# A change to a kernel

A Trainium2 kernel in raw Bass. Each change is traced through the code before it is run; then its result is given, and at the end why.

## The inputs

From the reference program:

~~~python
kernel_name = 'mk_conv_seq_d2_conv_nchw256_8c8d96'
~~~

The reference program's inputs, by name, type and shape:

~~~text
x: float32 [4, 256, 64, 64]
L0_conv_w1: float32 [128, 256, 7, 7]
L0_conv_b1: float32 [128]
L0_conv_w2: float32 [49, 128, 1, 1]
L0_conv_b2: float32 [49]
L1_conv_w1: float32 [64, 256, 1, 1]
L1_conv_g1: float32 [64]
L1_conv_b1: float32 [64]
L1_conv_w2: float32 [64, 64, 3, 3]
L1_conv_g2: float32 [64]
L1_conv_b2: float32 [64]
L1_conv_w3: float32 [256, 64, 1, 1]
L1_conv_g3: float32 [256]
L1_conv_b3: float32 [256]
~~~

## The kernel

This version passes the check below. Parts that the changes do not touch are left out, as marked.

~~~python
from contextlib import ExitStack
import numpy as np
import concourse.bass as bass
from concourse import mybir
F32 = mybir.dt.float32
F32R = mybir.dt.float32r
ALU = mybir.AluOpType
ACT = mybir.ActivationFunctionType
AX_X = mybir.AxisListType.X
P = 128
B, C, H, W = 4, 256, 64, 64
CB = C // P
K = 7
KK = K * K
KP = KK + 1
MID0 = 128
SH, SW = H // 2, W // 2
SPX = SH * SW
HALF = SPX // 2
HR = SH // 2
PAD = K // 2
NT = SH // 4
MID1 = 64
STEPS = 4 * B
# ... lines 25 to 27 left out
PAIRS = 2 * B
XC = W + 2 * PAD + 2
XLEN = SH * XC + 6
NF = K * KP
BANK = 10 * KP
JN = SW // 4 + 1
SIG = 4 * JN * 16
TWO, ONE, MINUS, HALF1, MHALF, ZERO, INF = range(7)
TAPS = {TWO: (0, 1), ONE: (2, 3), MINUS: (4, 5), HALF1: (6, 7), MHALF: (8, 9), ZERO: (10, 11), INF: (12,)}
NW = 13
DIRECT = {0: 10, 3: 12, 4: 11}
# ... lines 39 to 50 left out
BANKS = {TWO: 0, ONE: 1, MINUS: 2, HALF1: 1, MHALF: 0, ZERO: 2, INF: 1}
CHUNKS = len(ORDER)
NCHUNK = PAIRS * CHUNKS
RING = 5
XBUFS = 3
TBUFS = 2
SLOTS = CHUNKS // 2
LAG = 3
HALVES = 2 * PAIRS + LAG + 1
PXB = 12 * SW
TSTRIDE = PXB + 4
PXSTRIDE = 2 * NT * TSTRIDE - 4
BANDS = P * (PXSTRIDE + 4)
WIN = 10
# ... lines 65 to 68 left out
def chunk_of(k):
    s, c = divmod(k, CHUNKS)
    return s, ORDER[c][0], ORDER[c][1]
def chunk_at(s, point, cb):
    return CHUNKS * s + ORDER.index((point, cb))
BY_POOL = (ONE, MINUS)
# ... lines 75 to 81 stand in the diff
    y1_dram = nc.dram_tensor("y1_dram", (STEPS, MID1, SPX), F32, kind="Internal").ap()
    top = ExitStack()
    with top:
        def sem(name):
            return top.enter_context(nc.semaphore(name))
        def sb(stack, name, shape, dt=F32):
            return stack.enter_context(nc.sbuf_tensor(name, shape, dt))
        ps = top.enter_context(nc.psum_tensor("ps", [P, 8, 512], F32))
# ... lines 90 to 95 stand in the diff
        bn = sb(top, "bn", [P, 8])
        l0 = ExitStack()
        w_hi = sb(l0, "w_hi", [P, CB, NW, NF], F32R)
        w_lo = sb(l0, "w_lo", [P, CB, NW, NF], F32R)
        ring = sb(l0, "ring", [P, RING, 2, SIG], F32R)
        xbuf = sb(l0, "xbuf", [P, XBUFS, XLEN])
        pairs2 = sb(l0, "pairs2", [P, 4 * 8 * JN * 4])
# ... lines 103 to 109 stand in the diff
        edge = sb(l0r, "edge", [P, 8])
        inside = sb(l0r, "inside", [P, 4, K])
        smx = sb(l0r, "smx", [P, 2, 16])
        w2T = sb(l0r, "w2T", [P, KP])
        l0a = ExitStack()
        w1raw = sb(l0a, "w1raw", [P, CB, P, KK])
        wf = sb(l0a, "wf", [P, K, NF])
# ... lines 117 to 127 left out
        xT_hi = sb(l0b, "xT_hi", [P, 4, C], F32R)
        xT_lo = sb(l0b, "xT_lo", [P, 4, C], F32R)
        band_hi = sb(l0b, "band_hi", [P, 4, WIN, SW], F32R)
        band_lo = sb(l0b, "band_lo", [P, 4, WIN, SW], F32R)
        x1 = sb(l0b, "x1", [P, CB, HALF])
        x1_hi = sb(l0b, "x1_hi", [P, CB, HALF], F32R)
        x1_lo = sb(l0b, "x1_lo", [P, CB, HALF], F32R)
        y1 = sb(l0b, "y1", [MID1, 2, HALF])
        logit = sb(l0b, "logit", [P, 4, BANK])
        me = sb(l0b, "me", [P, BANK])
        mo = sb(l0b, "mo", [P, BANK])
        probs = sb(l0b, "probs", [P, 4, 4, KK])
# ... lines 140 to 153 left out
        scale = sb(l1, "scale", [P, 4])
# ... lines 155 to 165 left out
        zeroed, consts, masked = sem("zeroed"), sem("consts"), sem("masked")
        small_loaded, bn_loaded, w1_loaded = sem("small_loaded"), sem("bn_loaded"), [sem("w1_loaded0"), sem("w1_loaded1")]
        bands_zero, edge_done = sem("bands_zero"), sem("edge_done")
        prep_pe, prep_dve = sem("prep_pe"), sem("prep_dve")
        weff_done, whi_done, wf_done, wlo_done = sem("weff_done"), sem("whi_done"), sem("wf_done"), sem("wlo_done")
        v1_hi_done, v1_lo_done = sem("v1_hi_done"), sem("v1_lo_done")
        wmade, wsum_hi_done, wsum_lo_done = sem("wmade"), sem("wsum_hi_done"), sem("wsum_lo_done")
        x_loaded = [sem(f"x_loaded{i}") for i in range(XBUFS)]
        pads_done, a_done, b_done, c_done = sem("pads_done"), sem("a_done"), sem("b_done"), sem("c_done")
        sig_dve, sig_pool, sig_step = sem("sig_dve"), sem("sig_pool"), sem("sig_step")
# ... lines 176 to 182 stand in the diff
        xt_done, xT_hi_done, xT_lo_done = sem("xt_done"), sem("xT_hi_done"), sem("xT_lo_done")
        unit_done, x1_hi_done, x1_done, x1_lo_done = sem("unit_done"), sem("x1_hi_done"), sem("x1_done"), sem("x1_lo_done")
        y_done, yhalf_done, y1_done = sem("y_done"), sem("yhalf_done"), sem("y1_done")
        y1_stat = sem("y1_stat")
        x1_stored, y1_stored = [sem("x1_stored0"), sem("x1_stored1")], sem("y1_stored")
# ... lines 188 to 198 left out
        def schedule(q):
            conv = q // 2 if q < 2 * PAIRS else None
            first = SLOTS * q
            image = q - LAG if 0 <= q - LAG < STEPS else None
            tail = q - LAG - 1 if 0 <= q - LAG - 1 < STEPS else None
            coming = q - LAG + 1 if 0 <= q - LAG + 1 < STEPS else None
            soft = q // 2 - 1 if q % 2 == 0 and 0 <= q // 2 - 1 < PAIRS else None
            return conv, first, image, tail, coming, soft
# ... lines 207 to 213 left out
        def xflat(i):
            return xbuf[:, i % XBUFS, :]
# ... lines 216 to 219 left out
        def comb(s, i):
            return COMBOS * s + i + 1
# ... lines 222 to 225 left out
        def band_rows(t):
            lo, hi = band_cols(t)
            return slice((lo - SW) // SW, (hi - SW) // SW)
        def window_of(cols):
            return cols.rearrange("p (r f j) -> p r j f", f=4, j=8)
        def by_fours(tile):
            return tile.rearrange("p r (j f) -> p r j f", f=4)
        def wait_slot(eng, g, t):
            if t >= 4:
# ... lines 235 to 240 stand in the diff
            return y[64 * a:64 * a + 64, i, :].rearrange("p (r c) -> p r c", c=SW)
        def store_out(sp, u):
# ... lines 243 to 255 left out
        def _(sp):
# ... lines 257 to 303 left out
            def spill(s, first):
                sp.wait_ge(comb_done, comb(s, C_ZERO - 1 if first == 1 else C_INF))
                if s:
                    sp.wait_ge(add_done, 2 * s)
                cols = slice(1, 3) if first == 1 else slice(0, 4, 3)
                sp.dma_start(up[0:P - 2, cols, :], logit[2:P, cols, 0:3 * KP]).then_inc(spilled, 16)
                sp.dma_start(dn[2:P, cols, :], logit[0:P - 2, cols, BANK - 3 * KP:BANK]).then_inc(spilled, 16)
# ... lines 311 to 320 left out
            def load_raw(g, h):
# ... lines 322 to 326 left out
                src = bass.AP(tensor=bands.tensor, offset=(8 * h + g % 2) * TSTRIDE,
# ... lines 328 to 333 left out
            def store_y(g):
                sp.wait_ge(y1_done, 2 * g + 2)
                sp.dma_start(y1_dram[g], y1[:, :, :].rearrange("m h e -> m (h e)")).then_inc(y1_stored, 16)
            def load_y(i, last):
                n, a, b = i // 4, (i // 2) % 2, i % 2
                sp.wait_ge(y1_stored, 16 * (i + 1))
# ... lines 340 to 349 stand in the diff
                    load_xq(image, 2)
                if q % 2 == 1 and conv is not None:
                    load_x(2 * conv + XBUFS)
                if tail is not None:
                    store_y(tail)
# ... lines 355 to 400 left out
        def _(pool):
            for t in (ident[:, :], gavg[:, :], up[:, :, :], dn[:, :, :], w2T[:, KK:KP], b2row[:, KK:KP]):
# ... lines 403 to 412 stand in the diff
                    pool.wait_ge(masked, i)
                pool.affine_select(out=t, in_=t, compare_op=ALU.not_equal, fill=value, base=off, pattern=[[-1, P]],
                                   channel_multiplier=1).then_inc(masked, 1)
            pool.wait_ge(masked, len(puts))
            pool.memset(wide[:, :, :, :], 0.0).then_inc(zeroed, 1)
            def signal(k):
                s, point, cb = chunk_of(k)
                if point not in BY_POOL:
                    return
                pool.wait_ge(b_done, 2 * s + cb + 1)
                if k >= TBUFS:
                    pool.wait_ge(sig_lo_done, k - TBUFS + 1)
                two = pairs2.rearrange("p (m t b) -> p m t b", t=2, b=2)
                pool.tensor_tensor(whole[:, k % TBUFS, :].rearrange("p (m b) -> p m b", b=2), two[:, :, 1, :], two[:, :, 0, :],
                                   ALU.add if point == ONE else ALU.subtract).then_inc(sig_pool, 1)
            def sig_lo(k):
                pool.wait_ge(sig_hi_done, k + 1)
                pool.tensor_tensor(split(k, 1), positions(whole[:, k % TBUFS, :], 0, 2), split(k, 0).bitcast(F32), ALU.subtract
# ... lines 431 to 438 stand in the diff
                    return
                pool.wait_ge(sig_dve, signals(chunk_at(s, INF, cb)))
                pool.memset(xflat(i)[:, 0:2 * PAD], 0.0).then_inc(pads_done, 1)
                pool.memset(xflat(i)[:, XC - 2:XC - 2 + (SH - 1) * XC].rearrange("p (r c) -> p r c", c=XC)[:, :, 0:8], 0.0).then_inc(pads_done, 1)
                pool.memset(xflat(i)[:, SH * XC - 2:XLEN], 0.0).then_inc(pads_done, 1)
            def filter_lo(i):
                cb, j = divmod(i, len(WHOLES))
                pool.wait_ge(wsum_hi_done, i + 1)
# ... lines 447 to 466 stand in the diff
                slot(k)
            pool.wait_ge(chunk_done, NCHUNK)
            pool.wait_ge(sig_lo_done, NCHUNK)
# ... lines 470 to 481 left out
        def _(act):
            def copy(dst, src):
                return act.activation(dst, src, ACT.Copy)
# ... lines 485 to 491 stand in the diff
                    act.wait_ge(chunk_done, k - RING + 1)
                copy(split(k, 0), positions(whole[:, k % TBUFS, :], 0, 2)).then_inc(sig_hi_done, 1)
            def whole_hi(i):
                cb, j = divmod(i, len(WHOLES))
                act.wait_ge(wmade, MADE[6] * cb + WHOLE_AT[j])
                copy(w_hi[:, cb, WHOLES[j], :], wsum[:, i % 3, :]).then_inc(wsum_hi_done, 1)
            for i in range(CB * K):
# ... lines 499 to 514 stand in the diff
            def x_out(g, h):
                act.wait_ge(unit_done, len(UNITS) * g + (5 if h == 0 else 10))
                if h == 1:
                    act.wait_ge(y_done, 2 * g + 1)
                elif g:
                    act.wait_ge(y_done, 2 * g)
                for cb in range(CB):
                    copy(x1_hi[:, cb, :], psX[cb]).then_inc(x1_hi_done, 1)
                if h == 1:
                    act.wait_ge(x1_stored[0], 16 * (g + 1))
                elif g:
                    act.wait_ge(x1_stored[1], 16 * g)
                for cb in range(CB):
                    copy(x1[:, cb, :], psX[cb]).then_inc(x1_done, 1)
# ... lines 529 to 580 stand in the diff
                for a in range(2):
                    rows = slice(64 * a, 64 * a + 64)
                    for dst, ty in v2_blocks(v2_hi)[3 * a:3 * a + 3]:
                        copy(dst, v2_of(rows, ty)).then_inc(v_hi_done, 1)
                    copy(v3_hi[rows, a, :], psR[1][rows, C:2 * C]).then_inc(v_hi_done, 1)
# ... lines 586 to 628 left out
        def _(pe):
# ... lines 630 to 639 left out
            pe.wait_ge(prep_dve, 2)
            pe.matmul(psB[:, 0:KP], b1bc[:, :], w2T[:, :], start=True, stop=False)
            pe.matmul(psB[:, 0:KP], ones[:, :], b2row[:, :], start=False, stop=True).then_inc(prep_pe, 1)
            for i in range(CB * K):
# ... lines 644 to 655 stand in the diff
                s, point, cb = chunk_of(k)
                taps = TAPS[point]
                if part == 0:
                    if k in (0, 3):
                        pe.wait_ge(wlo_done, len(DIRECT) * (cb + 1))
                        pe.wait_ge(wsum_hi_done, len(WHOLES) * (cb + 1))
                        pe.wait_ge(wsum_lo_done, len(WHOLES) * (cb + 1))
                    pe.wait_ge(sig_lo_done, k + 1)
# ... lines 664 to 672 stand in the diff
                    at = 16 * (JN * rho + q)
                    hi, lo = (ring[:, k % RING, i, at:at + P] for i in range(2))
                    w = taps[q]
                    mm = mm3(ps[:, BANKS[point], KP * rho:KP * rho + NF], hi, lo, w_hi[:, cb, w, :], w_lo[:, cb, w, :],
                             (cb, q, rho) == (0, 0, 0), (cb, q, rho) == (CB - 1, len(taps) - 1, 3), skip_group_check=True)
                if part == 1:
                    mm.then_inc(chunk_done, 1)
            def band_T(g, t):
# ... lines 681 to 708 stand in the diff
                lo, hi = window(h, t)
                win = slice(lo - (4 * t - PAD), hi - (4 * t - PAD))
                for cb in range(CB):
                    cols = slice(cb * P, (cb + 1) * P)
                    mm = mm3(psX[cb][:, (lo - HR * h) * SW:(hi - HR * h) * SW],
                             xT_hi[:, t % 4, cols], xT_lo[:, t % 4, cols],
                             band_hi[:, t % 4, win, :], band_lo[:, t % 4, win, :],
                             first, t == TILES[h][-1], skip_group_check=True)
# ... lines 717 to 727 stand in the diff
                conv, first, image, tail, coming, soft = schedule(q)
                for part in range(2 * SLOTS + 1):
# ... lines 730 to 760 stand in the diff
                pe.wait_ge(v_loaded, 16 * 4)
                pe.wait_ge(comb_done, COMBOS * PAIRS)
                for k in range(2):
                    for t in range(6 - 3 * k):
                        mm = pe.transpose(psR[k][:, t * MID1:(t + 1) * MID1], v2raw[:, :, 6 * k + t::9],
                                          ident[0:MID1, 0:MID1])
                    if k == 1:
                        for cb in range(CB):
                            mm = pe.transpose(psR[1][:, C + cb * P:C + (cb + 1) * P], v3raw[:, cb, :, :], ident[:, :])
# ... lines 770 to 819 left out
        @block.vector
# ... lines 821 to 827 stand in the diff
                dve.tensor_reduce(edge[:, i:i + 1], cols, AX_X, ALU.add).then_inc(edge_done, 1)
            dve.wait_ge(edge_done, 6)
            dve.tensor_tensor(edge[:, 0:2], edge[:, 0:2], edge[:, 4:6], ALU.add).then_inc(edge_done, 1)
# ... lines 831 to 842 left out
            dve.tensor_copy(w2T[:, 0:KK], psU[:, 0:KK]).then_inc(prep_dve, 1)
            dve.wait_ge(v1_hi_done, 2)
            for kb in range(CB):
# ... lines 846 to 852 stand in the diff
                    dve.wait_ge(wmade, counted[0])
                dve.scalar_tensor_tensor(out=out, in0=a, scalar=factor, in1=b, op0=ALU.mult, op1=ALU.add).then_inc(wmade, 1)
# ... lines 855 to 865 left out
            def signal(k):
                s, point, cb = chunk_of(k)
                i = 2 * s + cb
                if point in BY_POOL:
                    return
                if k >= TBUFS:
                    dve.wait_ge(sig_lo_done, k - TBUFS + 1)
                dst = whole[:, k % TBUFS, :].rearrange("p (m b) -> p m b", b=2)
                at = [every_fourth(xflat(i), t) for t in range(6)]
                def make(factor, a, b, done):
                    dve.scalar_tensor_tensor(out=dst, in0=a, scalar=factor, in1=b, op0=ALU.mult, op1=ALU.add).then_inc(done, 1)
                if point == TWO:
                    dve.wait_ge(x_loaded[i % XBUFS], 16 * (i // XBUFS + 1))
                    if i >= XBUFS:
                        dve.wait_ge(pads_done, 3 * (i - XBUFS + 1))
                    make(-1.25, at[3], at[5], sig_step)
# ... lines 882 to 888 stand in the diff
                s, cb = divmod(i, 2)
                dve.wait_ge(sig_dve, signals(chunk_at(s, TWO, cb)))
                n = 2 * (SH * XC // 2 + 2)
                flat = xflat(i)
# ... lines 893 to 900 left out
            def signal_slot(k):
                k += RING - 1
                if 0 <= k < NCHUNK:
                    signal(k)
                    s, point, cb = chunk_of(k)
                    if point == TWO:
                        ab_of(2 * s + cb)
            for i in range(CB * K):
                cb, v = divmod(i, K)
                if v in DIRECT:
# ... lines 911 to 920 stand in the diff
                    signal_slot(-1)
# ... lines 922 to 953 stand in the diff
                dve.wait_ge(comb_done, COMBOS * (s + 1))
                for i, (t, r0) in enumerate(((up, 4), (dn, 3))):
                    part = logit[:, :, r0 * KP:(r0 + 3) * KP]
# ... lines 957 to 966 left out
            def softmax_end(s):
                dve.wait_ge(exp_done, s + 1)
                m = smx.rearrange("p i (w r) -> p i w r", r=4)
                dve.tensor_reduce(m[:, 0], probs[:, :, :, :], AX_X, ALU.add).then_inc(norm_done, 1)
# ... lines 971 to 1043 stand in the diff
                    rows = slice(64 * a, 64 * a + 64)
                    for k in range(3 * a, 3 * a + 3):
                        (lo, ty), (hi, _) = v2_blocks(v2_lo)[k], v2_blocks(v2_hi)[k]
                        minus(lo, v2_of(rows, ty), hi.bitcast(F32)).then_inc(v_lo_done, 1)
# ... lines 1048 to 1117 left out
def kernel(**inputs):
# ... lines 1119 to 1122 left out
    for name in _INS:
        a = np.ascontiguousarray(inputs[name])
        arrays[f"in_{name}"] = a
        args.append(nc.dram_tensor(f"in_{name}", a.shape, mybir.dt.from_np(a.dtype), kind="ExternalInput").ap())
    args.append(nc.dram_tensor("out_0", (B, C, H, W), F32, kind="ExternalOutput").ap())
# ... lines 1128 to 1130 left out
~~~

## The check

Each version is built for the chip and then run in the instruction-level simulator with its race detector on. The run must end, and the outputs must be finite and agree with the reference within bounds. A version can fail by a data race, a semaphore race, a deadlock, NaN or inf, wrong values, a read of memory that it has not written, or a refusal by the build. The simulator fills memory that was never written with NaN and refuses most reads of bytes that still belong to an earlier tile. The race detector takes semaphore waits and drains, with what follows from them, as order. Queue order serves between TensorE's matmuls and transposes, except in the row-tile case below; on another engine it does not order a compute instruction's write after an earlier compute instruction's read, whatever the distance. It also counts as data races, when nothing orders them, two engines on one PSUM bank and 32-partition quadrant, reads included; two matmuls from different row tiles of one tiling mode into one bank and quadrant; and two Pool instructions in which different Q7 cores both read or both write the same 16 partitions, the cores being counted from each operand's start partition. A wait on an engine's compute instruction covers its earlier compute instructions. Most reads of SBUF or PSUM bytes last written under another tensor's name are refused, padding included.

## Change 1, to the kernel above

~~~diff
--- before.py
+++ after.py
@@ -75,7 +75,7 @@
 def signals(k):
     mine = chunk_of(k)[1] in BY_POOL
     return sum((chunk_of(i)[1] in BY_POOL) == mine for i in range(k + 1))
-(C_ONE, C_BIAS, C_SUM, C_DIFF, C_TWO), C_HALF, C_MHALF, C_ZERO, C_INF, COMBOS = range(5), 8, 12, 16, 17, 18
+(C_ONE, C_SUM, C_DIFF, C_TWO), C_EVEN, C_ODD, C_HALF, C_ZERO, C_INF, COMBOS = range(4), 7, 8, 9, 13, 14, 15
 def build(nc, x, w1, b1, w2, b2, v1, g1, c1, v2, g2, c2, v3, g3, c3, out):
     bands = nc.dram_tensor("bands", (BANDS,), F32, kind="Internal").ap()
     x1_dram = nc.dram_tensor("x1_dram", (STEPS, CB, P, SPX), F32, kind="Internal").ap()
@@ -90,6 +90,7 @@
         psR = [ps[:, 0, :], ps[:, 1, :]]
         psX = [ps[:, 3, :], ps[:, 4, :]]
         psXT, psB, psU = ps[:, 5, :], ps[:, 6, :], ps[:, 7, :]
+        psW = [ps[:, 3, :], ps[:, 4, :], ps[:, 7, :], ps[:, 6, :]]
         ident = sb(top, "ident", [P, P])
         gavg = sb(top, "gavg", [P, P])
         stats1 = sb(top, "stats1", [MID1, 2 * STEPS, 6])
@@ -103,7 +104,7 @@
         whole = sb(l0, "whole", [P, TBUFS, SIG])
         l0r = ExitStack()
         v1pack = sb(l0r, "v1pack", [P, CB, P], F32R)
-        bias = sb(l0r, "bias", [P, KP])
+        bias = sb(l0r, "bias", [P, BANK])
         wide = sb(l0r, "wide", [P, 4, 4, K * SW])
         up = sb(l0r, "up", [P, 4, 3 * KP])
         dn = sb(l0r, "dn", [P, 4, 3 * KP])
@@ -176,7 +177,7 @@
         sig_hi_done, sig_lo_done, chunk_done = sem("sig_hi_done"), sem("sig_lo_done"), sem("chunk_done")
         comb_done, spilled, add_done = sem("comb_done"), sem("spilled"), sem("add_done")
         max_done, sub_done, exp_done = sem("max_done"), sem("sub_done"), sem("exp_done")
-        norm_done, probs_done = sem("norm_done"), sem("probs_done")
+        norm_done, probs_done, half_done = sem("norm_done"), sem("probs_done"), sem("half_done")
         scattered, raw_loaded = sem("scattered"), [sem("raw_loaded0"), sem("raw_loaded1")]
         bt_done, band_hi_done, band_lo_done = sem("bt_done"), sem("band_hi_done"), sem("band_lo_done")
         xq_loaded = [sem("xq_loaded0"), sem("xq_loaded1")]
@@ -235,6 +236,29 @@
                 eng.wait_ge(unit_done, len(UNITS) * g + last_unit(t - 4) + 1)
             elif g:
                 eng.wait_ge(unit_done, len(UNITS) * (g - 1) + last_unit(t + 4) + 1)
+        turns = []
+        for q in range(HALVES):
+            conv, first, image, tail, coming, soft = schedule(q)
+            for kind, of, i in (("band", image, 0), ("x", image, 0), ("band", image, 1), ("band", image, 2),
+                                ("proj", tail, 1), ("x", image, 1), ("band", image, 3), ("band", image, 4),
+                                ("x", image, 2), ("band", image, 5), ("band", image, 6), ("x", image, 3),
+                                ("band", image, 7), ("proj", image, 0)):
+                if of is not None:
+                    turns.append((kind, of, i))
+        turn_of = {t: n for n, t in enumerate(turns)}
+        def turn_bank(kind, g, i):
+            return ps[:, 5 + turn_of[kind, g, i] % 3, :]
+        def take_bank(eng, kind, g, i):
+            n = turn_of[kind, g, i]
+            if n >= 3:
+                before, gb, ib = turns[n - 3]
+                if before == "band":
+                    eng.wait_ge(band_lo_done, NT * gb + ib + 1)
+                elif before == "x":
+                    eng.wait_ge(xT_lo_done, 4 * gb + ib + 1)
+                else:
+                    eng.wait_ge(y1_done, 2 * gb + ib + 1)
+            return turn_bank(kind, g, i)
         def h1_part(h1, i, a):
             return h1[64 * a:64 * a + 64, i // 2, i % 2, a:a + SH, 1:SW + 1]
         def y_part(i, a):
@@ -340,10 +364,10 @@
                 sp.dma_start(y[64 * a:64 * a + 64, 2 * n + b, :], y1_dram[i]).then_inc(y_loaded[last], 16)
             def half(q):
                 conv, first, image, tail, coming, soft = schedule(q)
+                if soft is not None:
+                    spill(soft, 0)
                 if tail is not None:
                     store_x1(tail, 1)
-                if soft is not None:
-                    spill(soft, 0)
                 if q == 2 * PAIRS:
                     load_v()
                 if image is not None:
@@ -403,10 +427,11 @@
                 pool.memset(t, 0.0).then_inc(consts, 1)
             for t in (ones[:, :], inside[:, :, :]):
                 pool.memset(t, 1.0).then_inc(consts, 1)
+            pool.memset(bias[:, :], 0.0).then_inc(consts, 1)
             for c0, c1 in ((0, 2 * PAD), (2 * PAD + W, XC)):
                 pool.memset(xbuf[:, :, 0:SH * XC].rearrange("p i (r c) -> p i r c", c=XC)[:, :, :, c0:c1], 0.0).then_inc(consts, 1)
             pool.memset(xbuf[:, :, SH * XC:XLEN], 0.0).then_inc(consts, 1)
-            pool.wait_ge(consts, 11)
+            pool.wait_ge(consts, 12)
             puts = [(ident[:, :], 1.0, 0), (gavg[:, :], 0.5, 0), (gavg[:, :], 0.5, 64), (gavg[:, :], 0.5, -64)]
             for i, (t, value, off) in enumerate(puts):
                 if i:
@@ -431,8 +456,12 @@
                                    ).then_inc(sig_lo_done, 1)
             def c_of(i):
                 pool.wait_ge(b_done, i + 1)
-                n = 2 * (SH * XC // 2)
-                pool.tensor_tensor(xflat(i)[:, 0:n], xflat(i)[:, 4:n + 4], xflat(i)[:, 0:n], ALU.subtract).then_inc(c_done, 1)
+                n = SH * XC // 4
+                for j in range(4):
+                    if j:
+                        pool.wait_ge(c_done, 4 * i + j)
+                    a, b = (xflat(i)[:, o + n * j:o + n * (j + 1)] for o in (0, 4))
+                    pool.tensor_tensor(a, b, a, ALU.subtract).then_inc(c_done, 1)
             def pads(i):
                 s, cb = divmod(i, 2)
                 if i + XBUFS >= 2 * PAIRS:
@@ -447,20 +476,35 @@
                 w = WHOLES[j]
                 pool.tensor_tensor(w_lo[:, cb, w, :], wsum[:, i % 3, :], w_hi[:, cb, w, :].bitcast(F32), ALU.subtract
                                    ).then_inc(wsum_lo_done, 1)
+            def x_lo(g, h):
+                for cb in range(CB):
+                    pool.wait_ge(x1_done, 4 * g + 2 * h + cb + 1)
+                    pool.tensor_tensor(x1_lo[:, cb, :], x1[:, cb, :], x1_hi[:, cb, :].bitcast(F32), ALU.subtract
+                                       ).then_inc(x1_lo_done, 1)
             def slot(k):
-                if 0 <= k + RING - 1 < NCHUNK:
+                q, c = divmod(k, SLOTS)
+                conv, first, image, tail, coming, soft = schedule(q)
+                if c == 1 and tail is not None:
+                    x_lo(tail, 1)
+                if c == 6 and image is not None:
+                    x_lo(image, 0)
+                if k + RING - 1 < NCHUNK:
                     signal(k + RING - 1)
-                if 0 <= k + RING - 2 < NCHUNK:
+                if k + RING - 2 < NCHUNK:
                     sig_lo(k + RING - 2)
                 for i in range(2 * PAIRS):
-                    if k == chunk_at(i // 2, TWO, i % 2) - RING + 3:
+                    if i and k == chunk_at(i // 2, TWO, i % 2) - RING + 3:
                         c_of(i)
                     if k == chunk_at(i // 2, INF, i % 2) - RING + 2:
                         pads(i)
+            signal(1)
+            sig_lo(0)
+            signal(2)
+            sig_lo(1)
+            sig_lo(2)
             for i in range(5):
                 filter_lo(i)
-            for k in range(1 - RING, 0):
-                slot(k)
+            c_of(0)
             for i in range(5, CB * len(WHOLES)):
                 filter_lo(i)
             for k in range(NCHUNK):
@@ -485,7 +529,7 @@
             act.wait_ge(prep_pe, 3)
             for kb in range(CB):
                 copy(v1pack[:, kb, 0:MID1], psXT[:, kb * MID1:(kb + 1) * MID1]).then_inc(v1_hi_done, 1)
-            act.wait_ge(consts, 11)
+            act.wait_ge(consts, 12)
             def sig_hi(k):
                 made(act, k)
                 if k >= RING:
@@ -499,16 +543,17 @@
                 cb, v = divmod(i, K)
                 act.wait_ge(weff_done, i + 1)
                 if v in DIRECT:
-                    copy(w_hi[:, cb, DIRECT[v], :], psX[i % 2][:, 0:NF]).then_inc(whi_done, 1)
+                    copy(w_hi[:, cb, DIRECT[v], :], psW[i % 4][:, 0:NF]).then_inc(whi_done, 1)
                 if cb:
                     act.wait_ge(wmade, MADE[3] if v <= 3 else MADE[6])
-                copy(wf[:, v, :], psX[i % 2][:, 0:NF]).then_inc(wf_done, 1)
+                copy(wf[:, v, :], psW[i % 4][:, 0:NF]).then_inc(wf_done, 1)
+                if 1 <= i <= RING - 3:
+                    sig_hi(i - 1)
                 if v in (4, 5):
                     for j in range(3 * (v - 4), min(3 * (v - 3), 5)):
                         whole_hi(len(WHOLES) * cb + j)
-                if (cb, v) == (0, 5):
-                    for k in range(RING - 2):
-                        sig_hi(k)
+                if (cb, v) == (0, 4):
+                    sig_hi(RING - 3)
                 if v == 6:
                     for j in range(5, 10):
                         whole_hi(len(WHOLES) * cb + j)
@@ -529,52 +574,57 @@
             def xT(g, pt):
                 act.wait_ge(xt_done, 4 * g + pt + 1)
                 wait_slot(act, g, 2 * pt + 1)
-                copy(xT_hi[:, 2 * pt % 4:2 * pt % 4 + 2, :], psXT.rearrange("p (t c) -> p t c", c=C)).then_inc(xT_hi_done, 1)
+                copy(xT_hi[:, 2 * pt % 4:2 * pt % 4 + 2, :], turn_bank("x", g, pt).rearrange("p (t c) -> p t c", c=C)
+                     ).then_inc(xT_hi_done, 1)
             def bandhi(g, t):
                 act.wait_ge(bt_done, NT * g + t + 1)
                 wait_slot(act, g, t)
                 lo, hi = band_cols(t)
-                copy(by_fours(band_hi[:, t % 4, band_rows(t), :]), window_of(psB[:, lo:hi])).then_inc(band_hi_done, 1)
+                copy(by_fours(band_hi[:, t % 4, band_rows(t), :]), window_of(turn_bank("band", g, t)[:, lo:hi])).then_inc(band_hi_done, 1)
             def yhalf(g, h):
                 act.wait_ge(y_done, 2 * g + h + 1)
                 if g:
                     act.wait_ge(y1_stored, 16 * g)
-                copy(y1[:, h, :], psU[MID1:P, :]).then_inc(yhalf_done, 1)
+                copy(y1[:, h, :], turn_bank("proj", g, h)[MID1:P, :]).then_inc(yhalf_done, 1)
             def exponentials(s):
                 act.wait_ge(sub_done, s + 1)
                 act.activation(probs[:, :, :, :], probs[:, :, :, :], ACT.Exp).then_inc(exp_done, 1)
+            def half_product(s):
+                act.wait_ge(chunk_done, chunk_at(s, HALF1, CB - 1) + 1)
+                act.wait_ge(comb_done, comb(s, C_EVEN - 1))
+                act.activation(me[:, :], ps[:, BANKS[HALF1], 0:BANK], ACT.Copy, scale=16 / 9).then_inc(half_done, 1)
             def half(q):
                 conv, first, image, tail, coming, soft = schedule(q)
-                for c in range(SLOTS):
+                for part in range(2 * SLOTS):
+                    if part == 0 and tail is not None:
+                        x_out(tail, 1)
+                    if part == 4 and q % 2 == 1 and conv is not None:
+                        half_product(conv)
                     if image is not None:
-                        if c in (0, 1, 2):
-                            bandhi(image, c)
-                    if c == 0 and tail is not None:
-                        x_out(tail, 1)
-                    if c == 0 and image is not None:
-                        xT(image, 0)
-                    if c == 2 and image is not None:
-                        xT(image, 1)
-                    if c == 3 and image is not None:
-                        bandhi(image, 3)
-                    if conv is not None and first + c + RING - 2 < NCHUNK:
-                        sig_hi(first + c + RING - 2)
-                    if c == 1 and tail is not None:
+                        if part in (0, 2, 4):
+                            bandhi(image, part // 2)
+                        if part in (1, 5, 8):
+                            xT(image, part // 3)
+                        if part == 6:
+                            bandhi(image, 3)
+                        if part == 7:
+                            bandhi(image, 4)
+                        if part == 9:
+                            bandhi(image, 5)
+                        if part == 10:
+                            bandhi(image, 6)
+                        if part == 11:
+                            x_out(image, 0)
+                    if part == 6 and tail is not None:
                         yhalf(tail, 1)
-                    if c == 2 and soft is not None:
+                    if part == 6 and soft is not None:
                         exponentials(soft)
-                    if c == 3 and image is not None:
-                        bandhi(image, 4)
-                    if c == 4 and image is not None:
-                        xT(image, 2)
-                        bandhi(image, 5)
-                    if c == 5 and image is not None:
-                        bandhi(image, 6)
-                        x_out(image, 0)
-                    if c == 6 and image is not None:
-                        xT(image, 3)
-                        bandhi(image, 7)
-                        yhalf(image, 0)
+                    if part % 2 and conv is not None and first + part // 2 + RING - 2 < NCHUNK:
+                        sig_hi(first + part // 2 + RING - 2)
+                if image is not None:
+                    xT(image, 3)
+                    bandhi(image, 7)
+                    yhalf(image, 0)
             def prepare():
                 act.wait_ge(corners, 4)
                 act.wait_ge(vt_done, 2)
@@ -644,12 +694,14 @@
                 kb, v = divmod(i, K)
                 if v == 0:
                     pe.wait_ge(w1_loaded[kb], 16)
-                if i >= 2:
-                    pe.wait_ge(wf_done, i - 1)
-                    if (i - 2) % K in DIRECT:
-                        pe.wait_ge(wlo_done, len(DIRECT) * ((i - 2) // K) + sorted(DIRECT).index((i - 2) % K) + 1)
+                if i == 3:
+                    pe.wait_ge(prep_dve, 3)
+                if i >= 4:
+                    pe.wait_ge(wf_done, i - 3)
+                    if (i - 4) % K in DIRECT:
+                        pe.wait_ge(wlo_done, len(DIRECT) * ((i - 4) // K) + sorted(DIRECT).index((i - 4) % K) + 1)
                 for p in range(K):
-                    mm = pe.matmul(psX[i % 2][:, p * KP:(p + 1) * KP], w1raw[:, kb, :, (K - 1 - p) * K + v], w2T[:, :],
+                    mm = pe.matmul(psW[i % 4][:, p * KP:(p + 1) * KP], w1raw[:, kb, :, (K - 1 - p) * K + v], w2T[:, :],
                                    start=True, stop=True)
                 mm.then_inc(weff_done, 1)
             def conv_part(k, part):
@@ -664,9 +716,11 @@
                     if cb == 0:
                         if point in (TWO, ONE, MINUS):
                             if s:
-                                pe.wait_ge(comb_done, comb(s - 1, {TWO: C_ZERO - 1, ONE: C_INF, MINUS: C_ZERO}[point]))
+                                pe.wait_ge(comb_done, comb(s - 1, {TWO: C_ODD, ONE: C_INF, MINUS: C_ZERO}[point]))
+                        elif point == INF:
+                            pe.wait_ge(half_done, s + 1)
                         else:
-                            pe.wait_ge(comb_done, comb(s, {HALF1: C_ONE, MHALF: C_HALF - 1, ZERO: C_DIFF, INF: C_MHALF - 1}[point]))
+                            pe.wait_ge(comb_done, comb(s, {HALF1: C_ONE, MHALF: C_EVEN - 1, ZERO: C_DIFF}[point]))
                 todo = [(q, rho) for q in range(len(taps)) for rho in range(4)]
                 cut = len(todo) // 2
                 for q, rho in todo[:cut] if part == 0 else todo[cut:]:
@@ -681,28 +735,25 @@
                 pe.wait_ge(raw_loaded[0], 16 * (g + 1))
                 if t >= 3:
                     pe.wait_ge(raw_loaded[1], 16 * (g + 1))
-                if g or t:
-                    pe.wait_ge(band_lo_done, NT * g + t)
+                bank = take_bank(pe, "band", g, t)
                 for i in range(3):
                     tile = t - 1 + i
                     if 0 <= tile < NT:
                         src = raw[:, tile, (2 - i) * P:(3 - i) * P]
-                        mm = pe.transpose(psB[:, i * P:(i + 1) * P], src, ident[:, :])
+                        mm = pe.transpose(bank[:, i * P:(i + 1) * P], src, ident[:, :])
                 mm.then_inc(bt_done, 1)
             def x_T(g, pt):
                 pe.wait_ge(xq_loaded[pt % 2], 64 * g + 32 * (pt // 2 + 1))
-                if g or pt:
-                    pe.wait_ge(xT_lo_done, 4 * g + pt)
+                bank = take_bank(pe, "x", g, pt)
                 for t in range(2):
                     for kb in range(CB):
-                        mm = pe.transpose(psXT[:, t * C + kb * P:t * C + (kb + 1) * P],
+                        mm = pe.transpose(bank[:, t * C + kb * P:t * C + (kb + 1) * P],
                                           xq[:, pt % 2, kb, 4 * t:4 * t + 4, g % 2::2], ident[:, :])
                 mm.then_inc(xt_done, 1)
             def unit(g, i):
                 h, t = UNITS[i]
                 first = t == TILES[h][0]
                 if first and (g or h):
-                    pe.wait_ge(x1_lo_done, 4 * g + 2 * h)
                     pe.wait_ge(x1_done, 4 * g + 2 * h)
                 pe.wait_ge(band_lo_done, NT * g + t + 1)
                 pe.wait_ge(xT_lo_done, 4 * g + t // 2 + 1)
@@ -717,11 +768,11 @@
                 mm.then_inc(unit_done, 1)
             def proj(g, h):
                 pe.wait_ge(x1_lo_done, 4 * g + 2 * h + 2)
-                if g or h:
-                    pe.wait_ge(y1_done, 2 * g + h)
+                pe.wait_ge(x1_hi_done, 4 * g + 2 * h + 2)
+                bank = take_bank(pe, "proj", g, h)
                 for cb in range(CB):
                     for j, r in enumerate((x1_hi, x1_lo)):
-                        mm = pe.matmul(psU, v1pack[:, cb, :], r[:, cb, :],
+                        mm = pe.matmul(bank, v1pack[:, cb, :], r[:, cb, :],
                                        start=(cb == 0 and j == 0), stop=(cb == CB - 1 and j == 1))
                 mm.then_inc(y_done, 1)
             def half(q):
@@ -730,31 +781,38 @@
                     if image is not None:
                         if part in (0, 2, 4):
                             band_T(image, part // 2)
-                        if part in (1, 5, 8):
-                            x_T(image, part // 3)
-                        if part == 4:
+                        if part == 1:
+                            x_T(image, 0)
+                    if part == 5 and tail is not None:
+                        proj(tail, 1)
+                    if image is not None:
+                        if part == 5:
                             unit(image, 0)
-                        if part in (6, 7):
-                            band_T(image, part - 3)
-                            unit(image, part - 5)
+                            x_T(image, 1)
+                        if part == 6:
+                            band_T(image, 3)
+                            unit(image, 1)
+                        if part == 7:
+                            band_T(image, 4)
+                        if part == 8:
+                            unit(image, 2)
+                            x_T(image, 2)
                         if part == 9:
                             band_T(image, 5)
                             unit(image, 3)
                         if part == 10:
                             unit(image, 4)
                             band_T(image, 6)
-                        if part == 12:
-                            unit(image, 5)
+                        if part == 11:
                             x_T(image, 3)
                         if part == 13:
+                            unit(image, 5)
                             band_T(image, 7)
+                        if part == 14:
+                            unit(image, 6)
                             proj(image, 0)
-                            unit(image, 6)
-                        if part == 14:
                             for i in (7, 8, 9):
                                 unit(image, i)
-                    if part == 3 and tail is not None:
-                        proj(tail, 1)
                     if conv is not None and part < 2 * SLOTS:
                         conv_part(first + part // 2, part % 2)
             def prepare():
@@ -821,7 +879,7 @@
         def _(dve):
             def minus(dst, a, b):
                 return dve.tensor_tensor(dst, a, b, ALU.subtract)
-            dve.wait_ge(consts, 11)
+            dve.wait_ge(consts, 12)
             dve.wait_ge(masked, 4)
             for i, cols in enumerate((ident[:, 14::16], ident[:, 0::16], ident[:, 0:16], ident[:, P - 16:P],
                                       ident[:, 15::16], ident[:, 1::16])):
@@ -846,7 +904,8 @@
                 minus(v1pack[:, kb, MID1:P], psXT[:, kb * MID1:(kb + 1) * MID1],
                       v1pack[:, kb, 0:MID1].bitcast(F32)).then_inc(v1_lo_done, 1)
             dve.wait_ge(prep_pe, 4)
-            dve.tensor_copy(bias[:, :], psB[:, 0:KP]).then_inc(prep_dve, 1)
+            dve.tensor_copy(bias[:, 3 * KP:7 * KP].rearrange("p (r k) -> p r k", k=KP),
+                            psB[:, 0:KP].unsqueeze(1).to_broadcast([P, 4, KP])).then_inc(prep_dve, 1)
             counted = [0]
             def filter_op(out, factor, a, b):
                 if counted[0]:
@@ -882,7 +941,7 @@
                     dve.wait_ge(sig_step, i + 1)
                     make(0.25, at[1], dst, sig_dve)
                     return
-                dve.wait_ge(c_done, i + 1)
+                dve.wait_ge(c_done, 4 * (i + 1))
                 factor, a, b = {HALF1: (0.5, 1, 2), MHALF: (-0.5, 1, 2), ZERO: (-0.25, 0, 2), INF: (-0.25, 1, 3)}[point]
                 make(factor, at[a], at[b], sig_dve)
             def ab_of(i):
@@ -911,10 +970,10 @@
                     w = DIRECT[v]
                     dve.wait_ge(whi_done, len(DIRECT) * cb + sorted(DIRECT).index(v) + 1)
                     dve.wait_ge(wf_done, i + 1)
-                    minus(w_lo[:, cb, w, :], psX[i % 2][:, 0:NF], w_hi[:, cb, w, :].bitcast(F32)).then_inc(wlo_done, 1)
+                    minus(w_lo[:, cb, w, :], psW[i % 4][:, 0:NF], w_hi[:, cb, w, :].bitcast(F32)).then_inc(wlo_done, 1)
                 if v in (3, 6):
                     filters(cb, v)
-                if (cb, v) == (0, 4):
+                if (cb, v) == (0, 0):
                     for k in range(1 - RING, -1):
                         signal_slot(k)
                 if (cb, v) == (0, 6):
@@ -922,32 +981,27 @@
             def bank(i):
                 return ps[:, i, 0:BANK]
             def combine(s, i):
-                point = (ONE, ONE, MINUS, MINUS, TWO, TWO, TWO, TWO, HALF1, HALF1, HALF1, HALF1,
-                         MHALF, MHALF, MHALF, MHALF, ZERO, INF)[i]
-                dve.wait_ge(chunk_done, chunk_at(s, point, CB - 1) + 1)
+                point = (ONE, MINUS, MINUS, TWO, TWO, TWO, TWO, MHALF, MHALF, None, None, None, None, ZERO, INF)[i]
                 if s or i:
                     dve.wait_ge(comb_done, COMBOS * s + i)
-                m = bank(BANKS[point])
-                if i == C_ONE:
-                    dve.tensor_scalar(me[:, :], m, -2 / 3, None, ALU.mult).then_inc(comb_done, 1)
-                    return
-                if i == C_BIAS:
-                    own = me[:, 3 * KP:7 * KP].rearrange("p (r k) -> p r k", k=KP)
-                    dve.tensor_tensor(own, own, bias[:, :].unsqueeze(1).to_broadcast([P, 4, KP]), ALU.add).then_inc(comb_done, 1)
-                    return
+                if i == C_ONE and s >= 1:
+                    dve.wait_ge(probs_done, s)
                 if i == C_TWO and s:
                     dve.wait_ge(sub_done, s)
-                if i in (C_SUM, C_DIFF):
-                    dst, src, factor = (mo, me, -2 / 9) if i == C_SUM else (me, me, 2 / 9)
-                    dst, src = dst[:, :], src[:, :]
-                elif i < C_HALF:
+                if i == C_EVEN:
+                    dve.wait_ge(half_done, s + 1)
+                if C_HALF <= i < C_ZERO:
+                    y = i - C_HALF
+                    m, dst, src, factor = (me if y % 2 else mo)[:, :], logit[:, y, :], logit[:, y, :], 0.5 ** y
+                else:
+                    dve.wait_ge(chunk_done, chunk_at(s, point, CB - 1) + 1)
+                    m = bank(BANKS[point])
                     y = i - C_TWO
-                    dst, src, factor = logit[:, y, :], (me if y % 2 else mo)[:, :], 2 / 45 * 2 ** y
-                else:
-                    y, factor = ((i - C_HALF, 16 / 9 / 2 ** (i - C_HALF)) if i < C_MHALF else
-                                 (i - C_MHALF, 16 / 15 / (-2) ** (i - C_MHALF)) if i < C_ZERO else
-                                 (0, -2.0) if i == C_ZERO else (3, 1.0))
-                    dst = src = logit[:, y, :]
+                    dst, src, factor = ((logit[:, y, :], (me if y % 2 else mo)[:, :], 2 / 45 * 2 ** y) if C_TWO <= i < C_EVEN else
+                                        {C_ONE: (me[:, :], bias[:, :], -2 / 3), C_SUM: (mo[:, :], me[:, :], -2 / 9),
+                                         C_DIFF: (me[:, :], me[:, :], 2 / 9), C_EVEN: (mo[:, :], me[:, :], 16 / 15),
+                                         C_ODD: (me[:, :], me[:, :], -16 / 15), C_ZERO: (logit[:, 0, :], logit[:, 0, :], -2.0),
+                                         C_INF: (logit[:, 3, :], logit[:, 3, :], 1.0)}[i])
                 dve.scalar_tensor_tensor(out=dst, in0=m, scalar=factor, in1=src, op0=ALU.mult, op1=ALU.add).then_inc(comb_done, 1)
             def softmax_top(s):
                 dve.wait_ge(spilled, 64 * (s + 1))
@@ -971,73 +1025,73 @@
                 dve.wait_ge(norm_done, 3 * s + 1)
                 dve.reciprocal(smx[:, 1, :], smx[:, 0, :]).then_inc(norm_done, 1)
                 dve.wait_ge(norm_done, 3 * s + 2)
-                dve.tensor_tensor(probs[:, :, :, :], probs[:, :, :, :],
-                                  m[:, 1].unsqueeze(3).to_broadcast([P, 4, 4, KK]), ALU.mult).then_inc(norm_done, 1)
+                part = me[:, 0:16 * K].rearrange("p (w r v) -> p w r v", r=4, v=K)
+                dve.tensor_tensor(part, m[:, 1].unsqueeze(3).to_broadcast([P, 4, 4, K]),
+                                  inside[:, :, :].unsqueeze(2).to_broadcast([P, 4, 4, K]), ALU.mult).then_inc(norm_done, 1)
                 dve.wait_ge(norm_done, 3 * s + 3)
-                p = probs.rearrange("p w r (u v) -> p w (r u) v", v=K)
                 if s:
                     dve.wait_ge(scattered, 64 * s)
-                dve.tensor_tensor(wide.rearrange("p w r (u c) -> p w (r u) c", c=SW)[:, :, :, 0:K], p, inside[:, :, :].unsqueeze(2).to_broadcast([P, 4, 4 * K, K]), ALU.mult).then_inc(probs_done, 1)
-            def x_out(g, h):
+                dve.tensor_tensor(wide.rearrange("p w r (u c) -> p (w r) u c", c=SW)[:, :, :, 0:K],
+                                  probs.rearrange("p w r (u v) -> p (w r) u v", v=K),
+                                  me[:, 0:16 * K].rearrange("p (m v) -> p m v", v=K).unsqueeze(2).to_broadcast([P, 16, K, K]),
+                                  ALU.mult).then_inc(probs_done, 1)
+            def x_lo(g, h):
                 for cb in range(CB):
                     dve.wait_ge(x1_done, 4 * g + 2 * h + cb + 1)
-                    minus(x1_lo[:, cb, :], psX[cb], x1_hi[:, cb, :].bitcast(F32)).then_inc(x1_lo_done, 1)
+                    minus(x1_lo[:, cb, :], x1[:, cb, :], x1_hi[:, cb, :].bitcast(F32)).then_inc(x1_lo_done, 1)
             def xT(g, pt):
                 slots = slice(2 * pt % 4, 2 * pt % 4 + 2)
                 dve.wait_ge(xT_hi_done, 4 * g + pt + 1)
                 wait_slot(dve, g, 2 * pt + 1)
-                minus(xT_lo[:, slots, :], psXT.rearrange("p (t c) -> p t c", c=C), xT_hi[:, slots, :].bitcast(F32)
+                minus(xT_lo[:, slots, :], turn_bank("x", g, pt).rearrange("p (t c) -> p t c", c=C), xT_hi[:, slots, :].bitcast(F32)
                       ).then_inc(xT_lo_done, 1)
             def bandlo(g, t):
                 dve.wait_ge(band_hi_done, NT * g + t + 1)
                 wait_slot(dve, g, t)
                 lo, hi = band_cols(t)
-                minus(by_fours(band_lo[:, t % 4, band_rows(t), :]), window_of(psB[:, lo:hi]),
+                minus(by_fours(band_lo[:, t % 4, band_rows(t), :]), window_of(turn_bank("band", g, t)[:, lo:hi]),
                       by_fours(band_hi[:, t % 4, band_rows(t), :].bitcast(F32))).then_inc(band_lo_done, 1)
             def y_out(g, h):
                 dve.wait_ge(yhalf_done, 2 * g + h + 1)
-                dve.tensor_tensor(y1[:, h, :], psU[0:MID1, :], y1[:, h, :], ALU.add).then_inc(y1_done, 1)
+                dve.tensor_tensor(y1[:, h, :], turn_bank("proj", g, h)[0:MID1, :], y1[:, h, :], ALU.add).then_inc(y1_done, 1)
                 dve.wait_ge(y1_done, 2 * g + h + 1)
                 dve.bn_stats(stats1[:, 2 * g + h, :], y1[:, h, :]).then_inc(y1_stat, 1)
             def half(q):
                 conv, first, image, tail, coming, soft = schedule(q)
-                for c in range(SLOTS):
-                    if soft is not None and c == 0:
+                for part in range(2 * SLOTS):
+                    if part == 0 and soft is not None:
                         combine(soft, C_INF)
+                    if part == 0 and tail is not None:
+                        y_out(tail, 0)
                     if conv is not None:
-                        todo = ({5: (C_ONE, C_BIAS), 6: range(C_SUM, C_HALF)} if q % 2 == 0 else
-                                {2: range(C_HALF, C_MHALF), 3: range(C_MHALF, C_ZERO), 6: (C_ZERO,)})
-                        for i in todo.get(c, ()):
+                        todo = ({10: (C_ONE,), 12: range(C_SUM, C_EVEN)} if q % 2 == 0 else
+                                {6: range(C_EVEN, C_ZERO), 12: (C_ZERO,)})
+                        for i in todo.get(part, ()):
                             combine(conv, i)
-                    if image is not None and c in (0, 1, 2):
-                        bandlo(image, c)
-                    if c == 0 and tail is not None:
-                        x_out(tail, 1)
-                    if c == 0 and image is not None:
-                        xT(image, 0)
-                    if c == 1 and soft is not None:
+                    if part == 2 and conv is None and tail is not None:
+                        x_lo(tail, 1)
+                    if part == 4 and soft is not None:
                         softmax_top(soft)
-                    if c == 1 and tail is not None:
+                    if image is not None:
+                        if part in (1, 3, 5):
+                            bandlo(image, part // 2)
+                        if part in (2, 6, 9):
+                            xT(image, (2, 6, 9).index(part))
+                        if part in (7, 8):
+                            bandlo(image, part - 4)
+                        if part in (10, 11):
+                            bandlo(image, part - 5)
+                    if part == 7 and soft is not None:
+                        softmax_end(soft)
+                    if part == 7 and tail is not None:
                         y_out(tail, 1)
-                    if c == 2 and image is not None:
-                        xT(image, 1)
-                    if c == 2 and soft is not None:
-                        softmax_end(soft)
-                    if c == 3 and image is not None:
-                        bandlo(image, 3)
-                        bandlo(image, 4)
-                    if c == 4 and image is not None:
-                        xT(image, 2)
-                        bandlo(image, 5)
-                    if c == 5 and image is not None:
-                        bandlo(image, 6)
-                        x_out(image, 0)
-                    if c == 6 and image is not None:
-                        xT(image, 3)
-                        bandlo(image, 7)
-                        y_out(image, 0)
-                    if conv is not None:
-                        signal_slot(first + c)
+                    if part == 12 and conv is None and image is not None:
+                        x_lo(image, 0)
+                    if part % 2 and conv is not None:
+                        signal_slot(first + part // 2)
+                if image is not None:
+                    xT(image, 3)
+                    bandlo(image, 7)
             def prepare():
                 dve.wait_ge(v_hi_done, 8)
                 for a in range(2):
~~~

### Trace

1. Hunks in order.
- Constants: COMBOS goes from 18 to 15, with C_EVEN=7, C_ODD=8, C_HALF=9, C_ZERO=13, C_INF=14.
- `psW` = banks 3, 4, 7, 6.
- `bias` grows from KP=50 to BANK=500 columns. New semaphore `half_done`.
- `turns`/`take_bank` rotate banks 5, 6, 7.
- SP: `spill(soft, 0)` goes before `store_x1`.
- Pool: bias memset (consts 12), `c_of` in four parts, new `x_lo`, rewritten prologue.
- ACT: `psW`, earlier `sig_hi`, turn banks, `half_product`, half-slot schedule.
- PE: weff over four banks, new conv waits, turn banks, new schedule.
- DVE: broadcast bias, `psW`, new combine, softmax through `me`, `x_lo`, schedule.

2. Combine arithmetic. C_ONE gives me = -2/3·ONE + bias. SUM and DIFF both start from `me`, so mo and me carry the bias into all four y. HALF1=a and MHALF=b once gave 16/9·a/2^y + 16/15·b/(-2)^y. Now mo = 16/9·a + 16/15·b, me = 16/9·a − 16/15·b, scaled by 0.5^y and chosen by parity. These are equal. ZERO and INF keep −2 and 1. The point tuple has 15 entries, with None only where `C_HALF <= i < C_ZERO` takes the other branch.

3. Conv banks and `me`. Bank 0: MHALF waits C_EVEN-1=6 (last TWO), and the next TWO waits C_ODD. Bank 1: HALF1 waits C_ONE, INF waits `half_done`, ONE waits C_INF. Bank 2: ZERO waits C_DIFF, MINUS waits C_ZERO. Every reader precedes the next writer. Does ACT's write of `me` meet DVE reads? `half_product` waits comb 15s+7, after the last TWO combine, and C_EVEN waits `half_done`. C_ONE of pair s waits `probs_done` s; that softmax is at part 7 of the same half, before part 10. Closed.

4. Softmax. `part` is me[:, 0:112] of 500 columns, [P,4,4,7]; the next operand is [P,16,1,7] broadcast to [P,16,7,7], matching probs and wide. norm_done stays at three per pair. The product is probs × reciprocal × inside, as before. `softmax_top` waited for all 15(s+1) combos, so old `me` readers have ended.

5. Bias. Pool zeroes it, DVE waits consts 12 (6+2+1+2+1=12), then fills 3KP:7KP from bank 6. C_ONE at s=0 has no comb wait, but chunk_done follows PE's `prep_dve` 3. The space total cannot be formed; growth is 1800 bytes.

6. Weff banks. For i=0..3 the banks are 3, 4, 7, 6. Bank 7 fed w2T, which PE's `prep_dve` 2 precedes (the count's start is left out). Bank 6 is covered by `i == 3: wait prep_dve 3`. At i=4, PE waits wf_done 1 and wlo_done 1; at i=7, wf_done 4 and wlo_done 2; at i=13, wf_done 10. Each matches the use four earlier.

7. Prologue cycle? DVE at (0,0) makes signal 0 and `ab_of(0)`. Pool makes signal 1; ACT at i=1 does sig_hi(0); Pool does sig_lo(0), signal 2; ACT at i=2 does sig_hi(1); Pool sig_lo(1). ACT at i=4 does whole_hi 0..2, then sig_hi(2), freeing Pool for filter_lo(0). Wholes 0..2 fill the three `wsum` slots without needing filter_lo, so no cycle. Dropped signal(3): ORDER is left out, but PE's `k in (0, 3)` with `cb + 1` and DVE's `signal_slot(-1)` agree with chunk 3 being TWO on DVE. `c_of(0)` needs b_done 1, already made.

8. `c_of` quarters: n=32·72/4=576. Part 0 writes 0:576 and reads to 580; part 1 writes 576:1152 after c_done 1. Part 3 ends at 2304, reading to 2308. Old values are read before they are overwritten; DVE waits 4(i+1).

9. Turns against PE order. PE: band0, x0, band1, band2, proj(tail,1), x1, band3, band4, x2, band5, band6, x3, band7, proj(image,0). This is the list exactly. Band4 (turn 7) reuses the bank of proj(tail,1) and waits y1_done from DVE part 7. Band1 of the next half waits y_out(tail,0), DVE part 0. First turns have no wait, but come at q=3, after all prologue reads that k=0 and 3 wait for. ACT reads each bank before DVE through band_hi, xT_hi or yhalf counts. The Trainium skill says two engines on one bank and quadrant collide, reads included; these counts keep them apart.

10. Deadlock through odd part 6: DVE C_EVEN waits for MHALF's last chunk before part 7's y_out, for which PE's band4 waits. A last MHALF chunk at first+3 would lock. In the version before, band_T(4) likewise waited bandlo(3), placed after the MHALF combines at c=3, ahead of conv_part(first+3,1); since that version ends, MHALF's last chunk is at most first+2. By the same reasoning at c=2, HALF1 ends by first+2. ACT's part 4 then waits for PE part 5 at the latest, whose proj, unit 0 and x1 need only ACT parts 0 to 2. No cycle.

11. Rest of a half. ACT x_out(image,0) at part 11 needs units 0..4, issued by PE part 10; these need tiles DVE finishes by part 9. Pool x_lo at c=6 follows; proj(image,0) is at part 14. xT(3) waits unit 5, PE part 13, and ACT runs it after the parts. softmax_top at part 4 waits spills that SP now issues first. yhalf(image,0) waits the preceding store_y, whose y_out is part 7.

12. `x_lo` reads x1 and x1_hi in SBUF, legal for Pool. psX is now read by ACT alone, so `unit` needs only x1_done. x1 and x1_lo are reused after y_done, which follows x1_lo_done. Do Pool and DVE mix increments? Pool's last is image 12, h=0, value 50. DVE's first waits x1_done 51, behind y_done 25, behind a wait for 50. Ordered.

13. Forecast: no fault survives. The riskiest access is PE's write into the rotating banks, closed by the n−3 waits of `take_bank` in an order matching PE's. The left-out ORDER and space total keep some doubt; a pass is expected.

Verdict before the run: it passes the check (chance of passing: 83 in 100).

### Result

The version passed the check. It also gave the right result on a Trainium2 chip.

## Why change 1 passed

A near version failed with a data race:

~~~text
PsumBankConflict: PSUM bank conflict (core 0): PE WRITE(ps) and the earlier DVE READ(ps) both use PSUM bank 3, partitions 0-31, and nothing orders them: the earlier instruction is DVE instruction #596 and engine PE is only synchronized with DVE instructions through #593.
Prior Instruction I-10830 : DVE TensorTensor wait:S[x1_done]>=53 out=[dt.float32r@x1_lo_set:[[1024, 128], [1, 512]]] in=[dt.float32@ps_set+1536:[[4096, 128], [1, 512]], dt.float32@x1_hi_set:[[1024, 128], [1, 512]]] op=AluOpType.subtract  update:S[x1_lo_done]++1
[cut]
~~~

From that version to this one:

~~~diff
--- before.py
+++ after.py
@@ -1039,5 +1039,5 @@
                 for cb in range(CB):
                     dve.wait_ge(x1_done, 4 * g + 2 * h + cb + 1)
-                    minus(x1_lo[:, cb, :], psX[cb], x1_hi[:, cb, :].bitcast(F32)).then_inc(x1_lo_done, 1)
+                    minus(x1_lo[:, cb, :], x1[:, cb, :], x1_hi[:, cb, :].bitcast(F32)).then_inc(x1_lo_done, 1)
             def xT(g, pt):
                 slots = slice(2 * pt % 4, 2 * pt % 4 + 2)
~~~

The easiest place to break is `unit` reusing `psX`. The change deletes `pe.wait_ge(x1_lo_done, 4 * g + 2 * h)` and leaves only `x1_done`, an ACT count. That suffices only if ACT alone reads `psX`. It does: `x_out` copies `psX[cb]` to `x1_hi` and then to `x1`, each `x1_done` increment comes from a copy out of `psX`, and a wait on it covers the earlier ACT copies. `x_lo` now subtracts `x1_hi` from `x1`, both in SBUF.

The near version kept `psX[cb]` in DVE's `x_lo`. Its message names a DVE subtract that waits `x1_done` for 53, which is 4·13 + 2·0 + 0 + 1, so g=13, h=0, cb=0, reading bank 3. The PE writer's id is not printed; likely it is the first unit of h=1, which waits `x1_done` 54 and, from DVE, only `band_lo_done` and `xT_lo_done`, none of which counts this subtract. The message says that PE was ordered only through #593, not #596. The earlier kernel also read `psX` on DVE, but the deleted wait ordered it.

The rule, from the check, the message and the Trainium skill's PSUM page, is that two engines on one bank and quadrant must be ordered, reads included.

The trace in hindsight. The forecast was right. Step 12 decided it: "psX is now read by ACT alone, so `unit` needs only x1_done", which is exactly what the near version lacked. Its counts recompute: Pool ends at 50, DVE starts at 51, and `y_done` 25 stands between. Step 13 instead named the rotating banks as the riskiest access; the near run failed on bank 3, outside banks 5 to 7. Step 7 rested on the left-out `ORDER`, and step 11 on the left-out `UNITS` and `last_unit`; step 5 could not form the space total. The pass settles these doubts for the build and simulator, and the separate chip run gave the right result.

To carry over. When a change drops a wait that let TensorE reuse a PSUM bank, list every engine that still reads that bank and check that each one's last read is covered by a remaining wait.
